# A change to a kernel

A Trainium2 kernel in raw Bass. Each change is traced through the code before it is run; then its result is given, and at the end why.

## The inputs

From the reference program:

~~~python
kernel_name = 'mk_conv_attn_hybrid_d2_conv_nchw512_r2_a7524b'
~~~

The reference program's inputs, by name, type and shape:

~~~text
x: float32 [2, 256, 32, 32]
L0_conv_norm_w: float32 [256]
L0_conv_norm_b: float32 [256]
L0_conv_wq: float32 [256, 256]
L0_conv_bq: float32 [256]
L0_conv_wk: float32 [256, 256]
L0_conv_bk: float32 [256]
L0_conv_wv: float32 [256, 256]
L0_conv_bv: float32 [256]
L0_conv_wp: float32 [256, 256]
L0_conv_bp: float32 [256]
L1_attn_Wq: float32 [256, 256]
L1_attn_bq: float32 [256]
L1_attn_Wk: float32 [256, 256]
L1_attn_bk: float32 [256]
L1_attn_Wv: float32 [256, 256]
L1_attn_bv: float32 [256]
L1_attn_Wo: float32 [256, 256]
L1_attn_bo: float32 [256]
L1_ffn_Wg: float32 [256, 8]
L1_ffn_bg: float32 [8]
L1_ffn_W1: float32 [8, 256, 384]
L1_ffn_b1: float32 [8, 384]
L1_ffn_W2: float32 [8, 384, 256]
L1_ffn_b2: float32 [8, 256]
~~~

## The kernel

This version passes the check below. Parts that the changes do not touch are left out, as marked.

~~~python
from contextlib import ExitStack
import numpy as np
import concourse.bass as bass
from concourse import mybir
ALU = mybir.AluOpType
ACT = mybir.ActivationFunctionType
AX_X = mybir.AxisListType.X
F32 = mybir.dt.float32
F16 = mybir.dt.float16
U32 = mybir.dt.uint32
P = 128
B = 2
C = 256
CC = C // P
N = 1024
NT = N // P
# ... lines 17 to 25 left out
T = B * N
# ... lines 27 to 81 left out
def conv_attn_moe_kernel(nc, g, out):
    with ExitStack() as ctx:
        def sb(name, shape, dt=F32):
            return ctx.enter_context(nc.sbuf_tensor(name, shape, dt))
        def sem(name):
            return ctx.enter_context(nc.semaphore(name))
# ... lines 88 to 95 left out
        ps = ctx.enter_context(nc.psum_tensor("ps", [P, 8, 512], F32))
        psS = ps[:, 0:2, :].rearrange("p a n -> p (a n)")
        psV = ps[:, 2:6, :].rearrange("p a n -> p (a n)").rearrange("p (j c) -> p j c", c=C)
# ... lines 99 to 118 left out
        WQ, WK, WV, WP = range(4)
        prep = sb("prep", [P, 3 * 1024 + 256], F16)
        wpT = view(prep, 0, [CC, C], F32)
        A = [view(prep, 2 + i, [CC, C], F16) for i in range(2)]
        UW = [view(prep, 4 + 1.25 * i, [CC, C + 1], F16) for i in range(2)]
        gq = sb("gq", [P, CC])
        bo16 = [sb(f"bo16_{i}", [1, C], F16)[:, :] for i in "hl"]
# ... lines 126 to 134 stand in the diff
        l0 = sb("l0", [P, 24 * 1024], F16)
        x_sb = [view(l0, 24 * b, [CC, N], F32) for b in range(B)]
        h = [[view(l0, 24 * b + 8 + 4 * i, [CC, N], F16) for i in range(2)] for b in range(B)]
        z = [[view(l0, 24 * b + 16 + 4 * i, [CC, N], F16) for i in range(2)] for b in range(B)]
        bn = sb("bn", [P, B * CC, 2, 6])
        mv = sb("mv", [P, B * CC, 2])
        gn = sb("gn", [P, 8, B * CC])
# ... lines 142 to 146 left out
        uT = sb("uT", [P, 2, C + 1])
        u = [sb(f"u_{i}", [P, 2, C], F16) for i in "hl"]
        sm = sb("sm", [P, 5, B * NT])
        t1 = sb("t1", [P, B, NT, C])
        tst = sb("tst", [P, NT, 6])
# ... lines 152 to 164 left out
        val = [sb(f"val{b}", [P, NT, C]) for b in range(B)]
# ... lines 166 to 188 left out
        def step_fills(n):
            if n + 1 < B * NT:
# ... lines 191 to 197 left out
        for n in range(B * NT):
# ... lines 199 to 212 left out
            return sum(t == RING[f][0] for t, _, _ in RING[:f + 1])
        def high_count(f):
            return sum(hi for _, hi, _ in RING[:f + 1])
        filled, v_taken, a_taken, high_made = sem("filled"), sem("v_taken"), sem("a_taken"), sem("high_made")
        sums_full, sums_taken = sem("sums_full"), sem("sums_taken")
        def fills(name):
            return [f for f, (_, _, n) in enumerate(RING) if n == name]
# ... lines 220 to 225 stand in the diff
        inv32_in, inv_in = sem("inv32_in"), sem("inv_in")
        rows_ready, mean_ready, spread_ready, affine_ready = sem("rows_ready"), sem("mean_ready"), sem("spread_ready"), sem("affine_ready")
        h32_ready, h0_high, h0_low, h1_high, h1_low = sem("h32_ready"), sem("h0_high"), sem("h0_low"), sem("h1_high"), sem("h1_low")
        bias_ready, p_high, p_low, u_ready = sem("bias_ready"), sem("p_high"), sem("p_low"), sem("u_ready")
        var_ready, rstd_ready, xf32_ready, xf_high, xf_ready = (sem(n) for n in ("var_ready", "rstd_ready", "xf32_ready", "xf_high", "xf_ready"))
        spec_ready, peak_ready, exp_ready, weight_ready = (sem(n) for n in ("spec_ready", "peak_ready", "exp_ready", "weight_ready"))
        y_ready, y_high, y_low = sem("y_ready"), sem("y_high"), sem("y_low")
        cx_half, cx_high, cx_low0, cx_low1 = sem("cx_half"), sem("cx_high"), sem("cx_low0"), sem("cx_low1")
        shift_ready = sem("shift_ready")
        yn_ready, bo_high, bo_ready = sem("yn_ready"), sem("bo_high"), sem("bo_ready")
        crossed, wh_ready, vi_weighed = sem("crossed"), sem("wh_ready"), sem("vi_weighed")
        v_step = sem("v_step")
        root_ready = sem("root_ready")
        out_sem = sem("out_sem")
        consts_made = sem("consts_made")
        ACTV = nc.scalar.activation
        V, PL, PE = nc.vector, nc.gpsimd, nc.tensor
        xrows = nc.dram_tensor("token_rows_dram", (T, C), F32).ap()
        yrows = nc.dram_tensor("expert_rows_dram", (2 * T + TILES * P, C), F32).ap()
        late_consts = uT[:, :, :].rearrange("p a c -> p (a c)")
        small_a, small_b = (u[i][:, :, :].rearrange("p a c -> p (a c)").bitcast(F32) for i in range(2))
        const16 = late_consts[:, 0:2 * P + TT].bitcast(F16)
        ident16, before, all_ones, iota128 = (const16[:, k * P:(k + 1) * P] for k in range(4))
# ... lines 249 to 258 left out
        rows = [val[b][:, :, :] for b in range(B)]
# ... lines 260 to 287 left out
        outT = view(l0, 32, [B * CC, N], F32)
        tt = t1[:, :, :, :].rearrange("p b j c -> p (b j) c")
        ffn_in, b1_in, b2_in = sem("ffn_in"), sem("b1_in"), sem("b2_in")
        stage_in = [sem("stage_in0"), sem("stage_in1")]
        we_high, we_low = sem("we_high"), sem("we_low")
        row_out = sem("row_out")
        gate_ready, gexp_ready, choice_ready, perm_part, idx_ready, where_ready = (
            sem(n) for n in ("gate_ready", "gexp_ready", "choice_ready", "perm_part", "idx_ready", "where_ready"))
        gates_ready, weighed, pool_added, pool_combined = sem("gates_ready"), sem("weighed"), sem("pool_added"), sem("pool_combined")
        POOL_PAIRS, TURN_ORDER = (1, 5), (0, 2, 1, 3, 4, 6, 5, 7)
        OUT_PAIRS = ((0, 1), (2, 3), (6,), (4, 5), (7,))
        hot_ready, hot_weighed, hot_chosen = sem("hot_ready"), sem("hot_weighed"), sem("hot_chosen")
        gathered = [sem(f"gathered{k}") for k in range(6)]
        scattered = [sem(f"scattered{k}") for k in range(4)]
        first_copied, second_copied = sem("first_copied"), sem("second_copied")
        x_turned, xt_high, xt_low, hid_full, gelu_done, hid_high, hid_low, y_full, y_taken = (
            sem(n) for n in ("x_turned", "xt_high", "xt_low", "hid_full", "gelu_done", "hid_high", "hid_low", "y_full", "y_taken"))
        y_in = [[sem(f"y{c + 1}_in{q}") for q in range(8)] for c in range(2)]
        combined, out_turned, out_taken, last_taken = sem("combined"), sem("out_turned"), sem("out_taken"), sem("last_taken")
# ... lines 307 to 309 left out
            return ps[:, n, :].rearrange("p (k t) -> p k t", k=CC)
        block = ctx.enter_context(nc.Block())
        @block.sync
        def _(sp):
            for b in range(B):
                for k in range(CC):
# ... lines 316 to 322 stand in the diff
            for i, name in enumerate(["inv_hi", "inv_lo"]):
                sp.dma_start(inv[i][:, :], g[name]).then_inc(inv_in, 16)
            sp.wait_ge(sums_full, B * NT)
            sp.dma_start(inv32, g["inv_f32"]).then_inc(inv32_in, 16)
            sp.dma_start(wg_sb[:, :, :], g["L1_ffn_Wg"].rearrange("(k p) e -> p k e", p=P)).then_inc(ffn_in, 16)
            for e in range(E):
                sp.dma_start(b1_sb[:, E - 1 - e, :], g["L1_ffn_b1"][e].rearrange("(k p) -> p k", p=P), allow_slow_non_contiguous=True).then_inc(b1_in, 16)
            def stage_load(n):
                if n == 0:
                    sp.wait_ge(filled, FIRST[f"U{B * NT - 1}"] + 1)
# ... lines 333 to 338 left out
            sp.wait_ge(sums_full, B * NT)
            sp.wait_ge(u_ready, B * NT)
# ... lines 341 to 344 left out
            sp.wait_ge(spec_ready, B)
            for e in range(E):
                sp.dma_start(b2_all[:, E - 1 - e, :], g["L1_ffn_b2"][e].partition_broadcast(P)).then_inc(b2_in, 16)
            for b in range(B):
# ... lines 349 to 361 left out
                sp.wait_ge(out_taken, 1 + max(TURN_ORDER.index(q) for q in pairs))
                if TURN_ORDER[-1] in pairs:
                    sp.wait_ge(last_taken, 1)
                sp.dma_start(out[b].rearrange("(k p) a b -> p k (a b)", p=P)[:, :, of], outT[:, b * CC:(b + 1) * CC, of]).then_inc(out_sem, 16)
            sp.wait_ge(out_sem, 16 * len(OUT_PAIRS))
        @block.gpsimd
# ... lines 368 to 374 stand in the diff
                pool.dma_start(qkv_row[:, n * C:(n + 1) * C], g[f"L1_attn_{name}"].rearrange("(a n) -> a n", a=1)).then_inc(late_in, 16)
            pool.wait_ge(consts_made, 2)
            def group_root(b):
                wait_taken(pool, fills(f"gn{b}")[1])
                PL.tensor_tensor(gn[:, 3, b * CC:(b + 1) * CC], gn[:, 5, b * CC:(b + 1) * CC], half_neg[:, 0:CC], ALU.pow).then_inc(root_ready, 1)
            group_root(0)
# ... lines 381 to 385 left out
            for n in range(B * NT):
                if n == 2:
                    group_root(1)
                if n in (4, 5):
                    k = n - 4
                    pool.wait_ge(h1_high, k + 1)
                    PL.tensor_tensor(h[1][1][:, k, :], h32[:, k, :], h[1][0][:, k, :], ALU.subtract).then_inc(h1_low, 1)
                pool.wait_ge(p_high, n + 1)
# ... lines 394 to 400 stand in the diff
                o = (n % 2) * 2 * CC * H
                PL.tensor_tensor(experts[:, E - 1 - n // 2, o + CC * H:o + 2 * CC * H], stage[n % 2],
                                 experts[:, E - 1 - n // 2, o:o + CC * H], ALU.subtract).then_inc(we_low, 1)
            def cross_products(b):
                for half in range(2):
                    wait_taken(pool, fills(f"Q{b}")[NT * (half + 1) - 1])
                    a = slice(2 * half, 2 * half + 2)
                    for n, (qi, ki) in enumerate([(1, 0), (0, 1)]):
                        PL.tensor_tensor(cross_pool[b][n][:, a, :], qk[:, qi::2, 0:C][:, a, :], qk[:, ki::2, C:2 * C][:, a, :], ALU.mult).then_inc(crossed, 1)
            def weigh_imaginary(b):
                pool.wait_ge(wh_ready, b + 1)
                vi = val[b][:, 1::2, :].rearrange("p a (h d) -> p a h d", d=DK)
                for n, row in enumerate((4, 3)):
                    w = wh[:, row, :].rearrange("p (a h) -> p a h", h=HEADS).unsqueeze(3).to_broadcast([P, 4, HEADS, DK])
# ... lines 415 to 439 left out
            pool.wait_ge(row_out, 16 * B)
# ... lines 441 to 452 left out
            for n, q in enumerate(POOL_PAIRS):
                pool.wait_ge(weighed, n + 1)
                js = slice(2 * q, 2 * q + 2)
                PL.tensor_tensor(ygot[:, 0, js, :], ygot[:, 0, js, :], ygot[:, 1, js, :], ALU.add).then_inc(pool_added, 1)
                pool.wait_ge(pool_added, n + 1)
                PL.tensor_tensor(tt[:, js, :], tt[:, js, :], ygot[:, 0, js, :], ALU.add).then_inc(pool_combined, 1)
        @block.scalar
        def _(act):
            for n, name in enumerate(["wq", "wk", "wv", "wp"]):
                act.dma_start(wraw[:, n, :].rearrange("p (k c) -> p k c", k=CC),
                              g[f"L0_conv_{name}"].rearrange("(k p) c -> p k c", p=P)).then_inc(w_in, 16)
            for n, name in enumerate(["Wq", "Wk", "Wv", "Wo"]):
                act.dma_start(wraw[:, 4 + n, :].rearrange("p (k c) -> p k c", k=CC),
                              g[f"L1_attn_{name}"].rearrange("(k p) c -> p k c", p=P)).then_inc(aw_in, 16)
            def make_high(f, dst, src, **kw):
                act.wait_ge(filled, f + 1)
                ACTV(dst, src, ACT.Identity, **kw).then_inc(high_made, 1)
            def take(f, dst, src, **kw):
                act.wait_ge(filled, f + 1)
                ACTV(dst, src, ACT.Identity, **kw).then_inc(a_taken, 1)
            def attn_weight_high(w):
                f = FIRST[f"attnW{w}"]
                dst = woW[0][:, :, :] if w == 3 else qkvW[0][:, :, w * C:(w + 1) * C]
                make_high(f, dst, bank(f).rearrange("p (k c) -> p k c", k=CC))
            def normalise(b):
# ... lines 478 to 480 left out
                for k in range(CC):
                    q = b * CC + k
                    ACTV(h32[:, k, :], x_sb[b][:, k, :], ACT.Identity, bias=gn[:, 7, q:q + 1],
                         scale=gn[:, 6, q:q + 1]).then_inc(h32_ready, 1)
            def z_high(b, m, half):
                wait_taken(act, FIRST["small"])
                f = FIRST[f"G{b}_{m}_{half}"]
                make_high(f, z[b][0][:, m, half * 512:(half + 1) * 512], bank(f), bias=gq[:, m:m + 1])
            def x_high(b, m):
# ... lines 490 to 497 stand in the diff
            def xf_hi_part(b, i):
                act.wait_ge(xf32_ready, 2 * b + i + 1)
                part = slice(4 * i, 4 * i + 4)
                ACTV(xf[0][:, part, :], xf32[b][:, part, :], ACT.Identity).then_inc(xf_high, 1)
            def take_qkv(b, chunks=range(NT)):
                for k in range(2 * chunks[0], 2 * chunks[-1] + 2):
# ... lines 504 to 508 left out
            def delays(b):
                act.wait_ge(peak_ready, b + 1)
                ACTV(dspace[b][2][0:HEADS, :], dspace[b][0][0:HEADS, :], ACT.Exp, bias=top[:, 16:17], scale=1.0 / (N * DK)).then_inc(exp_ready, 1)
            def y_hi(b):
                for i in range(2):
                    act.wait_ge(y_ready, 2 * b + i + 1)
                    ACTV(Y[0][:, i::2, :], Y32[:, i::2, :], ACT.Identity).then_inc(y_high, 1)
            def cx_hi(b):
                wait_taken(act, FIRST[f"I{b}"] + 1)
                ACTV(cx[0][:, 0, :], cx32[:, 0, :], ACT.Identity).then_inc(cx_high, 1)
                for i, half in enumerate((slice(0, HALF), slice(HALF, N))):
# ... lines 520 to 523 left out
                    ACTV(cx[0][:, 1, half], cx32[:, 1, half], ACT.Identity).then_inc(cx_high, 1)
            def expert_high(n):
                act.wait_ge(stage_in[n % 2], 16 * (n // 2 + 1))
                if n == 0:
                    act.wait_ge(sums_full, B * NT)
# ... lines 529 to 535 left out
                ACTV(experts[:, E - 1 - n // 2, o:o + CC * H], stage[n % 2], ACT.Identity).then_inc(we_high, 1)
            def normal_rows(b):
                act.wait_ge(shift_ready, b + 1)
                for j in range(NT):
                    last = ACTV(rows[b][:, j, :], t1[:, b, j, :], ACT.Identity, bias=trs[:, 2, j:j + 1], scale=trs[:, 1, j:j + 1])
                last.then_inc(yn_ready, 1)
            def turned_tokens(b, parts=range(4)):
                for k in parts:
                    f = fills(f"YT{b}")[k]
                    take(f, tT[b][:, :, k * 2 * P:(k + 1) * 2 * P], bank(f).rearrange("p (k t) -> p k t", k=CC))
            normalise(0)
            f = FIRST["A"]
            make_high(f, A[0].rearrange("p k c -> p (k c)"), bank(f), scale=ATT_SCALE)
            f = FIRST["UW"]
# ... lines 550 to 575 stand in the diff
                if n == 7:
# ... lines 577 to 592 stand in the diff
            take_qkv(0, range(6, NT))
            out_bias_high()
            x_high(1, 0)
            x_high(1, 1)
            delays(0)
            take_qkv(1, range(5))
            y_hi(0)
# ... lines 600 to 619 left out
            ACTV(gt[:, 1, :], gt[:, 0, :], ACT.Exp).then_inc(gexp_ready, 1)
            act.wait_ge(hot_ready, 1)
            for c in range(2):
                last = ACTV(onehot_t[:, c * TT:(c + 1) * TT, TILES:], hot[:, c * TT:(c + 1) * TT, :], ACT.Identity, scale=float(c + 1))
# ... lines 624 to 626 left out
            def take_gathered(s):
# ... lines 628 to 630 left out
                ACTV(xT[0][:, s % 3, :], psx[s % 2], ACT.Identity).then_inc(xt_high, 1)
            def hidden_values(s):
# ... lines 633 to 636 left out
                for m in range(HC):
                    last = ACTV(hf[:, s % 3, m * P:(m + 1) * P], psh[s % 2][:, m * P:(m + 1) * P], ACT.Gelu,
                                bias=b1_sb[:, bass.ds(e, 1), m])
# ... lines 640 to 643 left out
                ACTV(hh[0][:, s % 3, :], hf[:, s % 3, :], ACT.Identity).then_inc(hid_high, 1)
# ... lines 645 to 649 left out
            def weigh(q):
                for c in range(2):
                    act.wait_ge(y_in[c][q], 16)
                    for j in (2 * q, 2 * q + 1):
                        last = ACTV(ygot[:, c, j, :], ygot[:, c, j, :], ACT.Identity, scale=gt[:, 2 + c, j:j + 1])
# ... lines 655 to 657 left out
            for n, q in enumerate(TURN_ORDER):
# ... lines 659 to 662 left out
                ACTV(out_part(q)[:, ks, :], out_bank(n)[:, ks, :], ACT.Identity).then_inc(out_taken, 1)
        @block.vector
        def _(dve):
            steps = [0]
            def step(ins):
                steps[0] += 1
                ins.then_inc(v_step, 1)
                dve.wait_ge(v_step, steps[0])
# ... lines 671 to 679 left out
            def channel_stats(b):
                for q in range(b * CC, (b + 1) * CC):
                    dve.wait_ge(x_in[q], 16)
                    for s in range(2):
                        last = V.bn_stats(bn[:, q, s, :], x_sb[b][:, q % CC, s * 512:(s + 1) * 512])
# ... lines 685 to 687 left out
            def group_mean(b):
                q = slice(b * CC, (b + 1) * CC)
                f = fills(f"gn{b}")[0]
                full(f)
                V.tensor_copy(gn[:, 1, q], bank(f)[:, 0:CC]).then_inc(v_taken, 1)
                wait_taken(dve, f)
                step(V.tensor_tensor(gn[:, 2, q], mv[:, q, 0], gn[:, 1, q], ALU.subtract))
                step(V.tensor_tensor(gn[:, 4, q], gn[:, 2, q], gn[:, 2, q], ALU.mult))
                V.tensor_tensor(gn[:, 4, q], gn[:, 4, q], mv[:, q, 1], ALU.add).then_inc(spread_ready, 1)
            def group_scale(b):
                f = fills(f"gn{b}")[1]
                full(f)
# ... lines 700 to 706 stand in the diff
                V.tensor_tensor(gn[:, 7, q], cols[:, NB, :], gn[:, 2, q], ALU.subtract).then_inc(affine_ready, 1)
            channel_stats(0)
            group_mean(0)
            f = FIRST["wpT"]
            full(f)
            V.tensor_copy(wpT.rearrange("p k c -> p (k c)"), bank(f)).then_inc(v_taken, 1)
            group_scale(0)
            group_affine(0)
            for k in range(CC):
                dve.wait_ge(h32_ready, k + 1)
# ... lines 717 to 737 left out
            def z_low(b, m, half):
                f = FIRST[f"G{b}_{m}_{half}"]
                s = slice(half * 512, (half + 1) * 512)
                low(f, z[b][1][:, m, s], bank(f), z[b][0][:, m, s], scalar=gq[:, m:m + 1], op0=ALU.add)
            def take_values(n):
                f = FIRST[f"U{n}"]
                full(f)
                V.tensor_tensor(uT[:, n % 2, :], bank(f)[:, 0:C + 1], ub_all, ALU.add).then_inc(v_taken, 1)
            def score_max(n):
                wait_taken(dve, FIRST[f"U{n}"])
                dve.wait_ge(s_full, n + 1)
                r = uT[:, n % 2, C:C + 1]
                step(V.reduce_max(sm[:, 0, n:n + 1], psS, AX_X))
                step(V.tensor_tensor(sm[:, 1, n:n + 1], sm[:, 0, n:n + 1], r, ALU.add))
                V.tensor_tensor(sm[:, 2, n:n + 1], r, sm[:, 1, n:n + 1], ALU.subtract).then_inc(bias_ready, 1)
            def weigh_values(n):
                dve.wait_ge(s_exp, n + 1)
                V.reciprocal(sm[:, 4, n:n + 1], sm[:, 3, n:n + 1]).then_inc(recip_ready, 1)
            def weigh_low(n):
                dve.wait_ge(recip_ready, n + 1)
                dve.wait_ge(u_high, n + 1)
                if n >= 2:
# ... lines 760 to 773 stand in the diff
                for j in range(NT):
                    last = V.bn_aggr(tmv[:, j, :], tst[:, j, :])
                step(last)
                V.tensor_scalar(trs[:, 0, :], tmv[:, :, 1], EPS_TOK, None, ALU.add).then_inc(var_ready, 1)
            def token_stats(b, done=0):
                step(token_moments(b, range(done, NT)))
                token_variance()
            def norm_shift():
                dve.wait_ge(rstd_ready, 1)
                V.scalar_tensor_tensor(out=trs[:, 2, :], in0=tmv[:, :, 0], scalar=-1.0, in1=trs[:, 1, :],
                                       op0=ALU.mult, op1=ALU.mult).then_inc(xshift_ready, 1)
            def token_norm(b):
                dve.wait_ge(rstd_ready, b + 1)
                for j in range(NT):
                    last = V.tensor_scalar(xn[:, j, :], t1[:, b, j, :], tmv[:, j, 0:1], trs[:, 1, j:j + 1],
                                           ALU.subtract, ALU.mult)
                step(last)
            def token_shift(b):
                dve.wait_ge(rstd_ready, B + b + 1)
                V.scalar_tensor_tensor(out=trs[:, 2, :], in0=tmv[:, :, 0], scalar=-1.0, in1=trs[:, 1, :],
                                       op0=ALU.mult, op1=ALU.mult).then_inc(shift_ready, 1)
            def fold_odd(b):
                V.tensor_tensor(xf32[b][:, 0:4, :], xn[:, 0:4, :], xn[:, 4:8, :], ALU.subtract)
            def fold_sum(b):
                V.tensor_tensor(fold[b], xn[:, 0:4, :], xn[:, 4:8, :], ALU.add).then_inc(xf32_ready, 1)
            def fold_even(b):
                x32 = xf32[b]
                dve.wait_ge(xf32_ready, 2 * b + 1)
                V.tensor_tensor(x32[:, 4:6, :], fold[b][:, 0:2, :], fold[b][:, 2:4, :], ALU.subtract)
                V.tensor_tensor(x32[:, 6:8, :], fold[b][:, 0:2, :], fold[b][:, 2:4, :], ALU.add).then_inc(xf32_ready, 1)
            def xf_low(b, i):
                part = slice(4 * i, 4 * i + 4)
                dve.wait_ge(xf_high, 2 * b + i + 1)
                V.tensor_tensor(xf[1][:, part, :], xf32[b][:, part, :], xf[0][:, part, :], ALU.subtract).then_inc(xf_ready, 1)
            def x_low(b, m, k):
                f = fills(f"D{b}_{m}")[k]
                s = slice(k * 512, (k + 1) * 512)
                low(f, xhat[1][:, m, s], bank(f), xhat[0][:, m, s])
            def cross_spectrum(b, halves=range(2)):
                for half in halves:
                    wait_taken(dve, fills(f"Q{b}")[NT * (half + 1) - 1])
                    a, ah = slice(2 * half, 2 * half + 2), slice(2 * half * HEADS, (2 * half + 2) * HEADS)
                    for n, (qi, ki) in enumerate([(0, 0), (1, 1)]):
                        pr = prod[b][n][:, a, :]
                        step(V.tensor_tensor(pr, qk[:, qi::2, 0:C][:, a, :], qk[:, ki::2, C:2 * C][:, a, :], ALU.mult))
                        V.tensor_reduce(cs[:, n, ah], pr.rearrange("p a (h d) -> p (a h) d", d=DK), AX_X, ALU.add)
                    for n in range(2):
                        dve.wait_ge(crossed, 4 * b + 2 * half + n + 1)
                        last = V.tensor_reduce(cs[:, 2 + n, ah], cross_pool[b][n][:, a, :].rearrange("p a (h d) -> p (a h) d", d=DK), AX_X, ALU.add)
# ... lines 823 to 827 left out
                V.tensor_tensor(spec[:, 0, :], rr, cs[:, 4, :], ALU.add)
# ... lines 829 to 831 left out
                V.tensor_tensor(spec[:, 1, :], cs[:, 7, :], cs[:, 5, :], ALU.add).then_inc(spec_ready, 1)
            def delays(b):
# ... lines 834 to 839 left out
                V.tensor_tensor(ep[:, 0, :], ev[:, 0, :], bank(fe)[hs, 0:QUARTER], ALU.add)
# ... lines 841 to 843 left out
                V.tensor_tensor(corr[:, 0:HALF], ep.rearrange("p a b -> p (a b)"), bank(fo)[hs, :], ALU.add)
# ... lines 845 to 855 left out
            def w_fold(b):
# ... lines 857 to 863 left out
                step(V.tensor_tensor(sums, w[:, 0:2 * q], w[:, 2 * q:4 * q], ALU.add))
                V.tensor_tensor(fd[:, 2 * q:3 * q], sums[:, 0:q], sums[:, q:2 * q], ALU.subtract)
                step(V.tensor_tensor(fd[:, 3 * q:4 * q], sums[:, 0:q], sums[:, q:2 * q], ALU.add))
# ... lines 867 to 872 left out
            def apply_delays(b):
# ... lines 874 to 883 left out
                step(V.tensor_tensor(w[3], w[2], w[1], ALU.add))
                def wide(ap):
                    return ap.unsqueeze(3).to_broadcast([P, 4, HEADS, DK])
# ... lines 887 to 897 left out
                V.tensor_tensor(yi, pr[1], heads(prod_pool[b][1]), ALU.add).then_inc(y_ready, 1)
# ... lines 899 to 901 left out
            def inverse(b, ms=range(CC)):
                for m in ms:
# ... lines 904 to 908 left out
                    V.tensor_tensor(ehalf[b][:, m, QUARTER:HALF], e0, bank(fe)[:, 0:QUARTER], ALU.add)
# ... lines 910 to 913 left out
                    first = V.tensor_tensor(cx32[:, m, 0:HALF], ee, bank(fo), ALU.add)
# ... lines 915 to 919 left out
                for i, half in enumerate((slice(0, HALF), slice(HALF, N))):
                    dve.wait_ge(cx_high, 3 * b + 2 + i)
                    V.tensor_tensor(cx[1][:, 1, half], cx32[:, 1, half], cx[0][:, 1, half], ALU.subtract).then_inc(cx_low1, 1)
            def add_attention(b, stats=False):
                for j in range(NT):
                    f = fills(f"O{b}")[j]
                    full(f)
                    V.scalar_tensor_tensor(out=t1[:, b, j, :], in0=bank(f)[:, 0:C], scalar=1.0 / (N * SPEC_SCALE),
                                           in1=t1[:, b, j, :], op0=ALU.mult, op1=ALU.add).then_inc(v_taken, 1)
                    if stats and j:
                        wait_taken(dve, fills(f"O{b}")[j - 1])
                        V.bn_stats(tst[:, j - 1, :], t1[:, b, j - 1, :])
                wait_taken(dve, f)
            def gate_take(b):
                for half, f in enumerate(fills(f"gate{b}")):
# ... lines 935 to 938 left out
            def gate_order(b):
                js = slice(b * NT, (b + 1) * NT)
                step(V.tensor_tensor(sc[:, js, :], sc[:, js, :], trs[:, 1, :].unsqueeze(2).to_broadcast([P, NT, E]), ALU.mult))
                step(V.tensor_tensor(sc[:, js, :], sc[:, js, :], bg_all[:, :].unsqueeze(1).to_broadcast([P, NT, E]), ALU.add))
# ... lines 943 to 952 left out
            def route():
# ... lines 954 to 957 left out
                for c in range(2):
                    last = V.tensor_tensor(by_tile(oh[:, c, :]), iota8.unsqueeze(1).to_broadcast([P, TT, E]),
                                           by_tile(chosen)[:, :, c].unsqueeze(2).to_broadcast([P, TT, E]), ALU.is_equal)
                step(last)
                V.tensor_tensor(oh[:, 2, :], oh[:, 0, :], oh[:, 1, :], ALU.add).then_inc(choice_ready, 1)
# ... lines 963 to 965 left out
                step(V.tensor_tensor_scan(upto, scan_mask, count, 0.0, ALU.mult, ALU.add))
                V.tensor_tensor(off, upto, count, ALU.subtract)
                step(V.tensor_tensor(by_expert(prods), by_expert(upto)[:, :, TT - 1].unsqueeze(2).to_broadcast([P, E, TT]),
                                     thresholds.unsqueeze(1).to_broadcast([P, E, TT]), ALU.is_gt))
                step(V.tensor_reduce(cum[:, 0, :], by_expert(prods), AX_X, ALU.add))
                step(V.tensor_tensor_scan(cum[:, 1, :], scan_mask[:, 1:1 + E], cum[:, 0, :], 0.0, ALU.mult, ALU.add))
                step(V.tensor_tensor(cum[:, 2, :], cum[:, 1, :], cum[:, 0, :], ALU.subtract))
                step(V.scalar_tensor_tensor(out=by_expert(off), in0=cum[:, 2, :].unsqueeze(2).to_broadcast([P, E, TT]), scalar=float(P),
                                            in1=by_expert(off), op0=ALU.mult, op1=ALU.add))
                step(V.tensor_tensor(by_tile(upto), off.rearrange("p (e j) -> p j e", e=E), by_tile(bank(f)[:, 0:TT * E]), ALU.add))
# ... lines 976 to 979 left out
                step(V.tensor_reduce(slot[:, 0, :], oh32.rearrange("p c (j e) -> p (c j) e", e=E), AX_X, ALU.add))
# ... lines 981 to 984 left out
                V.tensor_tensor(hot, iota_tile.unsqueeze(1).to_broadcast([P, 2 * TT, TILES]),
                                     slot[:, 2, :].unsqueeze(2).to_broadcast([P, 2 * TT, TILES]), ALU.is_equal).then_inc(hot_ready, 1)
                dve.wait_ge(hot_ready, 1)
                V.tensor_tensor(onehot_t[:, :, 0:TILES], hot, token_id.unsqueeze(2).to_broadcast([P, 2 * TT, TILES]), ALU.mult).then_inc(hot_weighed, 1)
                for q in range(0, 2 * TT, 8):
                    V.tensor_tensor(onehot_p[:, q:q + 8, :], iota128.unsqueeze(1).to_broadcast([P, 8, P]),
                                    slot[:, 1, q:q + 8].unsqueeze(2).to_broadcast([P, 8, P]), ALU.is_equal).then_inc(perm_part, 1)
# ... lines 992 to 997 left out
                step(V.tensor_tensor(after, iota_tile[0:1, :].unsqueeze(2).to_broadcast([1, TILES, E]),
                                     cum[0:1, 1, :].unsqueeze(1).to_broadcast([1, TILES, E]), ALU.is_ge))
                step(V.tensor_reduce(at_row[0:1, 0, :], after, AX_X, ALU.add))
                step(V.tensor_scalar(at_row[0:1, 1, :], at_row[0:1, 0, :], -1.0, float(E - 1), ALU.mult, ALU.add))
# ... lines 1002 to 1004 left out
                step(V.scalar_tensor_tensor(out=pf[:, 3, :], in0=pf[:, 1, :], scalar=float(T), in1=pf[:, 0, :], op0=ALU.mult, op1=ALU.add))
                step(V.tensor_tensor(pf[:, 4, :], pf[:, 2, :], spare_row, ALU.mult))
                step(V.scalar_tensor_tensor(out=pf[:, 2, :], in0=pf[:, 3, :], scalar=float(T), in1=pf[:, 4, :], op0=ALU.subtract, op1=ALU.add))
                V.tensor_copy(idx[:, 1, :], pf[:, 2, :]).then_inc(idx_ready, 1)
                dve.wait_ge(gexp_ready, 1)
                step(V.tensor_scalar(gt[:, 3, :], gt[:, 1, :], 1.0, None, ALU.add))
# ... lines 1011 to 1034 left out
            def take_result(s):
# ... lines 1036 to 1039 left out
                V.tensor_tensor(ysb[:, s % 4, :], psy[s % 2], b2_all[:, bass.ds(e, 1), :].rearrange("p a c -> p (a c)"), ALU.add).then_inc(y_taken, 1)
            def combine():
                for q in range(8):
                    if q in POOL_PAIRS:
                        continue
                    for c in range(2):
                        dve.wait_ge(y_in[c][q], 16)
                        for j in (2 * q, 2 * q + 1):
                            last = V.scalar_tensor_tensor(out=tt[:, j, :], in0=ygot[:, c, j, :], scalar=gt[:, 2 + c, j:j + 1],
                                                          in1=tt[:, j, :], op0=ALU.mult, op1=ALU.add)
                        if c == 0:
                            step(last)
                    last.then_inc(combined, 1)
                dve.wait_ge(out_turned, 9)
                V.tensor_copy(out_part(TURN_ORDER[-1])[:, 1, :], out_bank(0)[:, 1, :]).then_inc(last_taken, 1)
            f = FIRST["UW"]
            low(f, UW[1][:, :, 0:C], bank(f).rearrange("p (k c) -> p k c", k=CC), UW[0][:, :, 0:C])
            z_low(0, 0, 0)
            z_low(0, 1, 0)
# ... lines 1059 to 1099 stand in the diff
                if n == 7:
# ... lines 1101 to 1116 stand in the diff
            fold_sum(1)
            fold_even(1)
            xf_low(1, 0)
            xf_low(1, 1)
            cross_spectrum(0)
            for m in range(CC):
                for k in range(2):
                    x_low(1, m, k)
# ... lines 1125 to 1128 left out
            V.tensor_tensor(wg_sb[:, :, :], wg_sb[:, :, :], bank(f)[:, 0:E].unsqueeze(1).to_broadcast([P, CC, E]), ALU.subtract).then_inc(v_taken, 1)
# ... lines 1130 to 1136 left out
            for j in range(0, 6):
                V.bn_stats(tst[:, j, :], t1[:, 0, j, :])
            apply_delays(1)
            gate_take(0)
            token_stats(0, 6)
# ... lines 1142 to 1146 left out
            token_stats(1, NT - 1)
# ... lines 1148 to 1166 left out
        def _(pe):
            at = [0]
            def fill(name):
                f = at[0]
                at[0] += 1
                assert RING[f][2] == name
                if f < len(RING0):
                    if RING0[f] in RING0[:f]:
                        wait_taken(pe, f - 2)
                elif f < PHASE2 + 2:
                    wait_taken(pe, f - 2)
                elif f < PHASE2 + 4:
                    pe.wait_ge(s_exp, B * NT)
                elif f < PHASE2 + 8:
                    pe.wait_ge(sums_taken, (NT // 2) * B)
                else:
                    wait_taken(pe, f - 8)
                return bank(f)
            def product(dst, parts, more=()):
                seq = []
                for (lh, ll), (rh, rl) in parts:
                    seq += [(lh, rh), (lh, rl), (ll, rh)]
                seq += list(more)
                for n, (lhs, rhs) in enumerate(seq):
                    last = PE.matmul(dst, lhs, rhs, start=(n == 0), stop=(n == len(seq) - 1))
# ... lines 1192 to 1213 left out
            for m in range(CC):
                for o in range(CC):
                    last = PE.transpose(dst[:, m * C + o * P:m * C + (o + 1) * P], raw(WP, o)[:, m * P:(m + 1) * P], ident)
            last.then_inc(filled, 1)
            group_spreads(0)
            dst = fill("A")
            for m in range(CC):
# ... lines 1221 to 1227 stand in the diff
                for m in range(CC):
                    for o in range(CC):
                        PE.matmul(dst[:, col + m:col + m + 1], raw(w, o)[:, m * P:(m + 1) * P], cols[:, c, o:o + 1], start=(o == 0), stop=(o == CC - 1))
            for o in range(CC):
                PE.matmul(dst[:, 4:5], cols[:, BQ, o:o + 1].to_broadcast([P, P]), cols[:, BK, o:o + 1], start=(o == 0), stop=(o == CC - 1))
            for o in range(CC):
                last = PE.matmul(dst[:, 8:8 + C], cols[:, BV, o:o + 1].to_broadcast([P, P]), wpT[:, o, :], start=(o == 0), stop=(o == CC - 1))
# ... lines 1235 to 1247 left out
            def scores(n):
                b, i = n // NT, n % NT
                if n >= 1:
                    pe.wait_ge(s_exp, n)
                if i in (0, NT // 2):
                    wait_taken(pe, FIRST[f"G{b}_1_{2 * i // NT}"])
                for half in range(2):
                    last = product(psS[:, half * 512:(half + 1) * 512],
# ... lines 1256 to 1261 stand in the diff
                    wait_taken(pe, FIRST["UW"])
                for j in range(NT):
                    for k in range(CC):
                        PE.matmul(psV[:, j, k * P:(k + 1) * P], x_sb[b][:, k, j * P:(j + 1) * P], ident, is_transpose=True,
                                  start=(j % 2 == 0 and k == 0), stop=False, skip_group_check=True)
            def sum_values(n):
                b, i = n // NT, n % NT
                pe.wait_ge(p_low, n + 1)
                pe.wait_ge(u_ready, n + 1)
                for j in range(NT):
                    for l, r in ((0, 0), (0, 1), (1, 0)):
                        last = PE.matmul(psV[:, j, :], Pt[l][:, n % 2, j * P:(j + 1) * P], u[r][:, n % 2, :],
                                         start=False, stop=(i == NT - 1), skip_group_check=True)
                last.then_inc(sums_full, 1)
# ... lines 1276 to 1280 left out
            def spectra_even(b, m):
                pe.wait_ge(xf_ready, 2 * b + 2)
                cs_ = slice(m * P, (m + 1) * P)
                dst = fill(f"D{b}_{m}")
                for which in range(2):
                    last = product(dst[:, which * QUARTER:(which + 1) * QUARTER],
# ... lines 1287 to 1293 stand in the diff
                        more = [(dc_row[:, :], qkv_row[:, lo:lo + n])] if j == 6 else []
                        product(fill(f"Q{b}")[:, 0:n], [(hl(xhat, S, k, slice(j * P, (j + 1) * P)), hl(qkvW, S, k, slice(lo, lo + n))) for k in range(CC)],
                                more).then_inc(filled, 1)
            def correlate(b):
                pe.wait_ge(inv32_in, 16)
                pe.wait_ge(spec_ready, b + 1)
# ... lines 1300 to 1347 left out
            def turn_tokens(b, k):
                wait_taken(pe, fills(f"O{b}")[2 * k + 1])
                dst = fill(f"YT{b}")
                for m in range(CC):
                    for a in range(2):
                        last = PE.transpose(dst[:, m * 2 * P + a * P:m * 2 * P + (a + 1) * P], t1[:, b, 2 * k + a, m * P:(m + 1) * P], ident)
# ... lines 1354 to 1371 left out
            def hidden(s):
# ... lines 1373 to 1376 left out
                for m in range(HC):
                    for n, (l, r, k) in enumerate([(l, r, k) for k in range(CC) for l, r in ((0, 0), (0, 1), (1, 0))]):
# ... lines 1379 to 1384 left out
            def results(s):
# ... lines 1386 to 1389 left out
                for n, (l, r, m) in enumerate([(l, r, m) for m in range(HC) for l, r in ((0, 0), (0, 1), (1, 0))]):
# ... lines 1391 to 1404 left out
            for n in range(B * NT):
                scores(n)
                if n + 1 < B * NT:
# ... lines 1408 to 1434 left out
            sum_values(B * NT - 1)
# ... lines 1436 to 1492 left out
            for n, q in enumerate(TURN_ORDER):
# ... lines 1494 to 1505 left out
_INS = ['x', 'L0_conv_norm_w', 'L0_conv_norm_b', 'L0_conv_wq', 'L0_conv_bq', 'L0_conv_wk', 'L0_conv_bk',
        'L0_conv_wv', 'L0_conv_bv', 'L0_conv_wp', 'L0_conv_bp', 'L1_attn_Wq', 'L1_attn_bq', 'L1_attn_Wk',
        'L1_attn_bk', 'L1_attn_Wv', 'L1_attn_bv', 'L1_attn_Wo', 'L1_attn_bo', 'L1_ffn_Wg', 'L1_ffn_bg',
        'L1_ffn_W1', 'L1_ffn_b1', 'L1_ffn_W2', 'L1_ffn_b2']
def kernel(**inputs):
# ... lines 1511 to 1520 left out
    out = nc.dram_tensor("out_0_dram", (B, C, 32, 32), _mybir.dt.float32, kind="ExternalOutput").ap()
# ... lines 1522 to 1524 left out
~~~

## The check

Each version is built for the chip and then run in the instruction-level simulator with its race detector on. The run must end, and the outputs must be finite and agree with the reference within bounds. A version can fail by a data race, a semaphore race, a deadlock, NaN or inf, wrong values, a read of memory that it has not written, or a refusal by the build. The simulator fills memory that was never written with NaN and refuses most reads of bytes that still belong to an earlier tile.

## Change 1, to the kernel above

~~~diff
--- before.py
+++ after.py
@@ -126,9 +126,8 @@
         ub_all = view(late, 16, [C + 1], F32)
         qkvW = [sb(f"qkvW_{i}", [P, CC, 3 * C], F16) for i in "hl"]
         woW = [sb(f"woW_{i}", [P, CC, C], F16) for i in "hl"]
-        cols = sb("cols", [P, 5, CC])
-        NW, NB, BQ, BK, BV = range(5)
-        bp_all = sb("bp_all", [P, C])
+        cols = sb("cols", [P, 6, CC])
+        NW, NB, BQ, BK, BV, BP = range(6)
         bo_row = sb("bo_row", [1, C])
         qkv_row = sb("qkv_row", [1, 3 * C])
         bg_all = sb("bg_all", [P, E])
@@ -220,6 +219,7 @@
         def wait_taken(eng, f):
             eng.wait_ge(v_taken if RING[f][0] == "V" else a_taken, taken_count(f))
         s_full, s_exp = sem("s_full"), sem("s_exp")
+        x_biased = sem("x_biased")
         recip_ready, u_high, xshift_ready, xn_ready = sem("recip_ready"), sem("u_high"), sem("xshift_ready"), sem("xn_ready")
         x_in = [sem(f"x_in{q}") for q in range(B * CC)]
         w_in, aw_in, small_in, late_in, const_in, fwd_in = sem("w_in"), sem("aw_in"), sem("small_in"), sem("late_in"), sem("const_in"), sem("fwd_in")
@@ -316,7 +316,7 @@
                     sp.dma_start(x_sb[b][:, k, :], g["x"][b].rearrange("(k p) a b -> k p (a b)", p=P)[k]).then_inc(x_in[b * CC + k], 16)
                 if b == 0:
                     sp.dma_start(const[:, :], g["const_f32"]).then_inc(const_in, 16)
-                    for n, name in enumerate(["L0_conv_norm_w", "L0_conv_norm_b", "L0_conv_bq", "L0_conv_bk", "L0_conv_bv"]):
+                    for n, name in enumerate(["L0_conv_norm_w", "L0_conv_norm_b", "L0_conv_bq", "L0_conv_bk", "L0_conv_bv", "L0_conv_bp"]):
                         sp.dma_start(cols[:, n, :], g[name].rearrange("(k p) -> p k", p=P), allow_slow_non_contiguous=True).then_inc(small_in, 16)
             for i, name in enumerate(["fwd_hi", "fwd_lo"]):
                 sp.dma_start(fwd[i][:, :], g[name]).then_inc(fwd_in, 16)
@@ -368,7 +368,6 @@
         def _(pool):
             PL.memset(half_neg[:, :], -0.5).then_inc(consts_made, 1)
             PL.memset(mean_of_all[:, :], 1.0 / C).then_inc(consts_made, 1)
-            pool.dma_start(bp_all[:, :], g["L0_conv_bp"].partition_broadcast(P)).then_inc(late_in, 16)
             pool.dma_start(bo_row[:, :], g["L1_attn_bo"].rearrange("(a n) -> a n", a=1)).then_inc(late_in, 16)
             pool.dma_start(bg_all[:, :], g["L1_ffn_bg"].partition_broadcast(P)).then_inc(late_in, 16)
             for n, name in enumerate(["bq", "bk", "bv"]):
@@ -394,7 +393,7 @@
                 if n >= 2:
                     pool.wait_ge(sums_full, n - 1)
                 PL.tensor_tensor(Pt[1][:, n % 2, :], prob[:, n % 2, :], Pt[0][:, n % 2, :], ALU.subtract).then_inc(p_low, 1)
-                if n == 10:
+                if n == 9:
                     rstd(0)
             def expert_low(n):
                 pool.wait_ge(we_high, n + 1)
@@ -490,8 +489,16 @@
                 for k in range(2):
                     f = fills(f"D{b}_{m}")[k]
                     make_high(f, xhat[0][:, m, k * 512:(k + 1) * 512], bank(f))
+            def with_bias(b, k):
+                act.wait_ge(h32_ready, b * CC + k + 1)
+                ACTV(x_sb[b][:, k, :], x_sb[b][:, k, :], ACT.Identity, bias=cols[:, BP, k:k + 1]).then_inc(x_biased, 1)
+            def take_tokens(b):
+                act.wait_ge(sums_full, NT * (b + 1))
+                for j in range(0, NT, 2):
+                    ACTV(t1[:, b, j:j + 2, :], psV[:, j:j + 2, :], ACT.Identity).then_inc(sums_taken, 1)
             def token_norm():
                 act.wait_ge(xshift_ready, 1)
+                act.wait_ge(sums_taken, NT // 2)
                 for j in range(NT):
                     last = ACTV(xn[:, j, :], t1[:, 0, j, :], ACT.Identity, bias=trs[:, 2, j:j + 1], scale=trs[:, 1, j:j + 1])
                 last.then_inc(xn_ready, 1)
@@ -550,26 +557,30 @@
             make_high(f, UW[0][:, :, 0:C], bank(f).rearrange("p (k c) -> p k c", k=CC))
             z_high(0, 0, 0)
             z_high(0, 1, 0)
+            for k in range(CC):
+                with_bias(0, k)
             for n in range(B * NT):
                 act.wait_ge(bias_ready, n + 1)
                 if n >= 2:
                     act.wait_ge(p_low, n - 1)
                 ACTV(prob[:, n % 2, :], psS, ACT.Exp, bias=sm[:, 2, n:n + 1], accum_out=sm[:, 3, n:n + 1]).then_inc(s_exp, 1)
-                act.wait_ge(s_exp, n + 1)
+                act.wait_ge(recip_ready, n + 1)
                 if n >= 2:
                     act.wait_ge(sums_full, n - 1)
+                ACTV(u[0][:, n % 2, :], uT[:, n % 2, 0:C], ACT.Identity, scale=sm[:, 4, n:n + 1]).then_inc(u_high, 1)
+                act.wait_ge(s_exp, n + 1)
                 ACTV(Pt[0][:, n % 2, :], prob[:, n % 2, :], ACT.Identity).then_inc(p_high, 1)
-                act.wait_ge(recip_ready, n + 1)
-                ACTV(u[0][:, n % 2, :], uT[:, n % 2, 0:C], ACT.Identity, scale=sm[:, 4, n:n + 1]).then_inc(u_high, 1)
                 if n in (1, 2):
                     z_high(0, n - 1, 1)
                 if n == 2:
                     normalise(1)
+                if 3 <= n <= 5:
+                    attn_weight_high(n - 3)
                 if n in (3, 4):
                     act.wait_ge(h32_ready, CC + n - 2)
                     ACTV(h[1][0][:, n - 3, :], h32[:, n - 3, :], ACT.Identity).then_inc(h1_high, 1)
-                if 3 <= n <= 5:
-                    attn_weight_high(n - 3)
+                if n in (4, 5):
+                    with_bias(1, n - 4)
                 if n == 6:
                     z_high(1, 0, 0)
                     z_high(1, 1, 0)
@@ -577,16 +588,19 @@
                     attn_weight_high(3)
                 if n in (8, 9):
                     z_high(1, n - 8, 1)
-                if n == 11:
+                if n == NT:
+                    take_tokens(0)
+                if n == 10:
                     token_norm()
                 if n in (12, 13):
                     xf_hi_part(0, n - 12)
                 if n in (14, 15):
                     x_high(0, n - 14)
             def out_bias_high():
-                act.wait_ge(late_in, 16 * 6)
+                act.wait_ge(late_in, 16 * 5)
                 act.wait_ge(filled, FIRST[f"U{B * NT - 1}"] + 1)
                 ACTV(bo16[0], bo_row[:, :], ACT.Identity, scale=N * SPEC_SCALE).then_inc(bo_high, 1)
+            take_tokens(1)
             take_qkv(0, range(6))
             xf_hi_part(1, 0)
             xf_hi_part(1, 1)
@@ -700,7 +714,7 @@
                 V.tensor_scalar(gn[:, 5, b * CC:(b + 1) * CC], bank(f)[:, 0:CC], EPS_CONV, None, ALU.add).then_inc(v_taken, 1)
             def group_affine(b):
                 q = slice(b * CC, (b + 1) * CC)
-                dve.wait_ge(small_in, 16 * 5)
+                dve.wait_ge(small_in, 16 * 6)
                 dve.wait_ge(root_ready, b + 1)
                 step(V.tensor_tensor(gn[:, 6, q], gn[:, 3, q], cols[:, NW, :], ALU.mult))
                 step(V.tensor_tensor(gn[:, 2, q], gn[:, 1, q], gn[:, 6, q], ALU.mult))
@@ -760,14 +774,9 @@
                     dve.wait_ge(sums_full, n - 1)
                 V.scalar_tensor_tensor(out=u[1][:, n % 2, :], in0=uT[:, n % 2, 0:C], scalar=sm[:, 4, n:n + 1],
                                        in1=u[0][:, n % 2, :], op0=ALU.mult, op1=ALU.subtract).then_inc(u_ready, 1)
-            def take_tokens(b):
-                dve.wait_ge(sums_full, NT * (b + 1))
-                for j in range(0, NT, 2):
-                    V.tensor_tensor(t1[:, b, j:j + 2, :], psV[:, j:j + 2, :],
-                                    bp_all[:, :].unsqueeze(1).to_broadcast([P, 2, C]), ALU.add).then_inc(sums_taken, 1)
-                dve.wait_ge(sums_taken, (NT // 2) * (b + 1))
             def token_moments(b, js):
                 for j in js:
+                    dve.wait_ge(sums_taken, NT // 2 * b + j // 2 + 1)
                     last = V.bn_stats(tst[:, j, :], t1[:, b, j, :])
                 return last
             def token_variance():
@@ -1059,41 +1068,37 @@
             take_values(0)
             for n in range(B * NT):
                 if n == NT + 1:
-                    dve.wait_ge(late_in, 16 * 6)
-                    take_tokens(0)
+                    token_moments(0, range(0, 4))
                 score_max(n)
                 if n + 1 < B * NT:
                     take_values(n + 1)
+                if n == 1:
+                    group_mean(1)
+                if n == 2:
+                    group_scale(1)
+                if n == 10:
+                    norm_shift()
+                if n == 11:
+                    dve.wait_ge(xn_ready, 1)
+                    fold_odd(0)
+                if n == 12:
+                    fold_sum(0)
+                if n == 13:
+                    fold_even(0)
+                if n == 14:
+                    xf_low(0, 1)
+                if n == 15:
+                    x_low(0, 0, 1)
+                weigh_values(n)
+                weigh_low(n)
                 if n == 0:
                     channel_stats(1)
                 if n == 2:
-                    group_scale(1)
-                if n in (9, 10):
-                    last = token_moments(0, range(4 * n - 36, 4 * n - 32))
-                if n == 11:
-                    norm_shift()
-                if n == 12:
-                    dve.wait_ge(xn_ready, 1)
-                    fold_odd(0)
-                if n == 13:
-                    fold_even(0)
-                if n == 15:
-                    x_low(0, 0, 1)
-                weigh_values(n)
-                if n == 1:
-                    group_mean(1)
-                if n == 2:
                     group_affine(1)
+                if n in (1, 2):
+                    z_low(0, n - 1, 1)
                 if 3 <= n <= 5:
                     attn_weight_low(n - 3)
-                if n == 10:
-                    step(last)
-                    token_variance()
-                if n == 13:
-                    xf_low(0, 0)
-                weigh_low(n)
-                if n in (1, 2):
-                    z_low(0, n - 1, 1)
                 if n == 6:
                     z_low(1, 0, 0)
                     z_low(1, 1, 0)
@@ -1101,16 +1106,16 @@
                     attn_weight_low(3)
                 if n in (8, 9):
                     z_low(1, n - 8, 1)
-                if n == 12:
-                    fold_sum(0)
+                if n == 9:
+                    step(token_moments(0, range(4, NT)))
+                    token_variance()
                 if n == 13:
-                    xf_low(0, 1)
+                    xf_low(0, 0)
                 if n == 14:
                     x_low(0, 0, 0)
                 if n == 15:
                     x_low(0, 1, 0)
                     x_low(0, 1, 1)
-            take_tokens(1)
             token_stats(1)
             token_norm(1)
             fold_odd(1)
@@ -1221,7 +1226,7 @@
                 for o in range(CC):
                     last = PE.matmul(dst[:, m * C:(m + 1) * C], raw(WQ, o)[:, m * P:(m + 1) * P], raw(WK, o), start=(o == 0), stop=(o == CC - 1))
             last.then_inc(filled, 1)
-            pe.wait_ge(small_in, 16 * 5)
+            pe.wait_ge(small_in, 16 * 6)
             wait_taken(pe, FIRST["wpT"])
             dst = fill("small")
             for col, w, c in ((0, WK, BQ), (2, WQ, BK)):
@@ -1256,6 +1261,7 @@
                                    [(hl(z[b], S, k, slice(i * P, (i + 1) * P)), hl(h[b], S, k, slice(half * 512, (half + 1) * 512))) for k in range(CC)])
                 last.then_inc(s_full, 1)
             def residual(b):
+                pe.wait_ge(x_biased, CC * (b + 1))
                 if b:
                     pe.wait_ge(sums_taken, (NT // 2) * b)
                 else:
@@ -1287,7 +1293,7 @@
                                    [(hl(xf, S, 4 + 2 * which + k, cs_), tuple(even(t, which, k) for t in fwd)) for k in range(2)])
                 last.then_inc(filled, 1)
             def project(b, chunks=range(NT)):
-                pe.wait_ge(late_in, 16 * 6)
+                pe.wait_ge(late_in, 16 * 5)
                 wait_taken(pe, fills(f"D{b}_1")[1])
                 for j in chunks:
                     for lo, n in ((0, 512), (512, 256)):
~~~

### Trace

1. Hunks in order.
- `cols` grows to [P, 6, CC] with index `BP`; `bp_all` goes.
- New semaphore `x_biased`.
- SP: a sixth DMA on `small_in`.
- Pool: the `bp_all` DMA on `late_in` goes.
- Pool: `rstd(0)` moves from n == 10 to n == 9.
- ACT: new `with_bias` (in place on `x_sb`) and `take_tokens` (psV, banks 2-5, to `t1`, `sums_taken`); `token_norm` gains a wait.
- ACT loop: `u[0]` before `Pt[0]`, `attn_weight_high` before `h1_high`, `with_bias` at n = 4, 5, `take_tokens(0)` at n = 8, `token_norm` at n = 10, `take_tokens(1)` after the loop; `late_in` 16*5.
- DVE: `small_in` 16*6; `take_tokens` gone; `token_moments` waits on `sums_taken`.
- DVE loop: stats, group and fold calls move, `xf_low(0, 1)` from the end of n = 13 to the middle of n = 14.
- PE: `small_in` 16*6, `x_biased` in `residual`, `late_in` 16*5 in `project`.

2. DMA counts. `small_in` gets six DMAs, 96 in total, and both printed waits ask for 96. `late_in` gets bo, bg, bq, bk, bv: five, 80 in total, and both remaining printed waits ask for 80. Each wait is for the full total, which is what the Trainium skill's DMA page requires for landed data. Closed for the printed waits.

3. The removed DVE wait on `late_in`. Does `gate_order` read `bg_all` unordered? PE `project` waits `late_in` 80 before each Q matmul and its `filled` increment; `take_qkv` on ACT takes those banks, and `cross_spectrum` waits with `wait_taken(dve, fills("Q{b}")...)` before DVE reaches `gate_order`. The chain DMA, PE, ACT, DVE is complete. Closed.

4. Who writes `cols[:, BP, k]` before `with_bias(0, k)`? The SP DMA, n = 5. ACT waits `h32_ready` k+1, which needs its own `normalise(0)`, built on the affine values; `group_affine(0)` waits `small_in` 96 before `affine_ready`. The waits opening `normalise` are left out, but the affine columns are its operands. The operand is an fp32 [P, 1] bias in SBUF, legal for ACT. Layout: partition p of block k holds channel k*128+p, and `x_sb[b][:, k, :]` has the same channel per partition, so x + bp is formed and the transposes carry it into psV. It replaces the former add of `bp_all` along the channel axis. Values agree.

5. In-place write to `x_sb[b]`. Other readers printed: `bn_stats`, `normalise`, `residual`. Stats finish before the mean and affine chain, hence before h32. `normalise` k is ordered by `h32_ready >= b*CC+k+1`: 1, 2 for b = 0 and 3, 4 for b = 1. `residual(0)` waits `x_biased` 2 and `residual(1)` waits 4. Increments come from ACT alone: two before the loop, one at n = 4, one at n = 5. No race.

6. Could `residual(0)` block PE before ACT reaches `with_bias(0, ...)`? ACT first runs `z_high(0, 0, 0)` and `z_high(0, 1, 0)`, which need the G0_0_0 and G0_1_0 fills. If PE called `residual(0)` before those fills, a cycle would follow. The call lies in left-out lines; the b = 0 branch waits for UW taken, which places it after UW and does not place it against G. This stays a residual risk, not a finding.

7. psV and `sums_taken`. ACT at n = 8 waits `sums_full` 8, copies four pairs of tiles (one bank each) and raises `sums_taken` to 4. `residual(1)` waits 4 before overwriting banks 2-5. After the loop `take_tokens(1)` waits 16 and raises it to 8; ring fills PHASE2 + 4 to PHASE2 + 7 wait for 8. Scores use banks 0-1. PE and ACT never meet in banks 2-5.

8. Does ACT reach `take_tokens(0)`? It first does `z_high(1, 0, 1)` at n = 8. In the old code DVE did `z_low(1, 0, 1)` at n = 8 before its own `take_tokens(0)` at n = 9, so the fill already had to precede `residual(1)`. `sum_values(7)` needs `u_ready` 8 and `p_low` 8, both from n = 7. No cycle. `x_biased` 4 is available from n = 5.

9. DVE readers of `t1`. At n = 9 `token_moments(0, range(0,4))` waits 1, 1, 2, 2; at the end of n = 9 it waits 3, 3, 4, 4. For b = 1 it waits 5 to 8. The later `token_stats(0, 6)` and `token_stats(1, NT - 1)` meet already reached values. `tst` slots 0-7 are separate, VectorE is a strict FIFO queue, and `step` on the last `bn_stats` precedes `bn_aggr`. Closed.

10. The `rstd` chain. DVE raises `var_ready` at the end of n = 9; before it, it needs `u_high` 10, the z high part at ACT n = 9 and `sums_taken` 4. None needs Pool's `p_low` 11. Pool has issued `p_low` 10 before `rstd(0)`. DVE n = 10 `norm_shift` waits `rstd_ready` 1, then raises `xshift_ready`; ACT n = 10 `token_norm` comes after it. DVE n = 11 waits `xn_ready`, raised at ACT n = 10. No cycle. `xn` and `xf32` placements are left out.

11. Folds. n = 12: `fold_sum` gives `xf32_ready` 1, ACT n = 12 makes part 0. n = 13: `fold_even` waits 1, gives 2; ACT makes part 1; DVE `xf_low(0, 0)` waits `xf_high` 1. n = 14: `xf_low(0, 1)` waits 2, satisfied by ACT n = 13. `xf_ready` 2 now comes after `score_max(14)` and `take_values(15)`. If PE ran `spectra_even(0, 0)` before scores(14) or before filling U15, it would hang. Takes are counted in ring order and DVE takes U15 before D0_0, so U15 is filled first; in the loop `scores(n)` opens each iteration, and the U{n+1} fill follows it. U15 therefore belongs to iteration 14, after scores(14). Closed as far as this order shows.

12. ACT reorder. `u[0]` slot n%2 is guarded by `sums_full >= n-1`, and PE's sum also waited `u_ready`, so DVE's read is done. `Pt[0]` follows the same wait, and `s_exp` n+1 precedes its read of `prob`. `p_high` now depends on `recip_ready`; DVE between `score_max(n)` and `weigh_values(n)` must therefore not need `p_high` n+1. n = 1: `group_mean(1)` needs gn1's fill; its bank comes after U2, and PE needs only `p_low` 1 and `u_ready` 1 for `sum_values(0)`. n = 2: `group_scale(1)` keeps its place. n = 11 needs only ACT n = 10. Closed.

13. Group order. `channel_stats(1)` now ends n = 0, before `group_mean(1)`. `group_affine(1)` follows `weigh_low(2)`; Pool's `group_root(1)` at n = 2 needs only the `group_scale(1)` take. ACT `normalise(1)` comes after `z_high(0, 1, 1)`. DVE take order stays U2, gn1, G0_0_1 and U3, gn1, G0_1_1, so `taken_count` still matches. `attn_weight_high` and `h1_high` use different semaphores; Pool n = 4 and 5 want `h1_high` 1 and 2 from ACT n = 3 and 4.

14. Weighing. No certain fault appears. The riskiest new access is the in-place bias on `x_sb`, closed by `h32_ready` before it and `pe.wait_ge(x_biased, CC * (b + 1))` after it. The main remaining doubt is a deadlock from the unseen place of `residual(0)`. The forecast is a pass.

Verdict before the run: it passes the check (chance of passing: 82 in 100).

### Result

The version passed the check. It also gave the right result on a Trainium2 chip.

## Why change 1 passed

A near version failed with a data race:

~~~text
PsumBankConflict: PSUM bank conflict (core 0): DVE READ(ps) and the earlier Activation READ(ps) both use PSUM bank 2, partitions 0-31, and nothing orders them: the earlier instruction is Activation instruction #59 and engine DVE is only synchronized with Activation instructions through #58.
Prior Instruction I-734 : ACT Activation wait:S[sums_full]>=8 out=[dt.float32@t1_set:[[4096, 128], [1, 512]]] in=[dt.float32@ps_set+1024:[[4096, 128], [1, 512]], 0, 1, 0] func=ActivationFunctionType.Identity  update:S[sums_taken]++1
Current Instruction I-2759 : DVE BNStats wait:S[sums_full]>=8 out=[dt.float32@tst_set:[[48, 128], [1, 6]]] in=[dt.float32@ps_set+1024:[[4096, 128], [1, 256]]] 
~~~

From that version to this one (the hunks that bear on the fault; 4 others are left out):

~~~diff
--- before.py
+++ after.py
@@ -775,12 +775,7 @@
                 V.scalar_tensor_tensor(out=u[1][:, n % 2, :], in0=uT[:, n % 2, 0:C], scalar=sm[:, 4, n:n + 1],
                                        in1=u[0][:, n % 2, :], op0=ALU.mult, op1=ALU.subtract).then_inc(u_ready, 1)
-            def sums_moments(b):
-                dve.wait_ge(sums_full, NT * (b + 1))
-                for j in range(NT):
-                    last = V.bn_stats(tst[:, j, :], psV[:, j, :])
-                last.then_inc(sums_seen, 1)
-                dve.wait_ge(sums_seen, b + 1)
             def token_moments(b, js):
                 for j in js:
+                    dve.wait_ge(sums_taken, NT // 2 * b + j // 2 + 1)
                     last = V.bn_stats(tst[:, j, :], t1[:, b, j, :])
                 return last
@@ -1074,5 +1069,5 @@
             for n in range(B * NT):
                 if n == NT + 1:
-                    sums_moments(0)
+                    token_moments(0, range(0, 4))
                 score_max(n)
                 if n + 1 < B * NT:
@@ -1114,4 +1107,7 @@
                 if n in (8, 9):
                     z_low(1, n - 8, 1)
+                if n == 9:
+                    step(token_moments(0, range(4, NT)))
+                    token_variance()
                 if n == 13:
                     xf_low(0, 0)
@@ -1121,7 +1117,5 @@
                     x_low(0, 1, 0)
                     x_low(0, 1, 1)
-            sums_moments(1)
-            token_variance()
-            dve.wait_ge(sums_taken, (NT // 2) * B)
+            token_stats(1)
             token_norm(1)
             fold_odd(1)
~~~

The easiest place to break is the evacuation of `psV`, now on ACT, next to statistics on DVE. Here DVE never reads `psV` for moments: `token_moments` reads `t1` in SBUF, and only after `dve.wait_ge(sums_taken, NT // 2 * b + j // 2 + 1)`. That gives 1, 1, 2, 2, 3, 3, 4, 4 for b = 0 and 5 to 8 for b = 1, so each two-tile copy has completed before its rows are read.

The near version's `sums_moments` read `psV[:, j, :]` after `sums_full` alone. I-734, the ACT copy, and I-2759, the DVE `BNStats`, both start at `ps_set+1024`, which is bank 2 at 512 fp32 per bank, and both wait only `sums_full>=8`. The message names the pair: DVE was synchronized with Activation through #58, while the copy is #59. In the printed lines `sums_seen` is raised and waited on only by DVE, after its own reads, so it orders nothing between the two readers.

The deciding rule is stated by the message and by the Trainium skill's PSUM page: two engines may not access one bank and quadrant together, reads against reads included. The page reports status 1004 and wrong data. The near version on a chip: not run.

The in-place bias is ordered by `h32_ready` before it and `pe.wait_ge(x_biased, CC * (b + 1))` after it.

The trace in hindsight. The forecast was right. Step 9 decided it: its counts 1, 1, 2, 2, then 3, 3, 4, 4, then 5 to 8 recompute correctly. Step 7 kept PE and ACT apart in banks 2-5. Step 14 ranked the bias on `x_sb` as riskiest; the near run instead shows the bank shared by ACT and DVE as a hazard.

The pass settles the doubts about the place of `residual(0)` in step 6 and about a hang in steps 8, 10, 11 and 12. Steps 3, 6, 10, 11 and 12 rested partly on left-out lines: the call of `gate_order`, the call of `residual(0)`, the placement of `xn` and `xf32`, and the order of the PE loop. The chip run gave the right result.

To carry over. When the copy out of PSUM moves to another engine, check that every other engine's read of those banks, even a read against a read, is ordered with it, or reads the SBUF copy after a wait counted per piece.
